# A change to a kernel

A Trainium2 kernel in raw Bass. Each change is traced through the code before it is run; then its result is given, and at the end why.

## The inputs

The reference program's inputs, by name, type and shape:

~~~text
dense_ctx: float32 [2048, 16]
ids: int32 [2048, 39]
tbl_0: float32 [1000, 32]
tbl_1: float32 [125000, 32]
tbl_2: float32 [12500, 32]
tbl_3: float32 [1250, 32]
tbl_4: float32 [1000, 32]
tbl_5: float32 [1250, 32]
tbl_6: float32 [125000, 32]
tbl_7: float32 [125000, 32]
tbl_8: float32 [1250, 32]
tbl_9: float32 [1250, 32]
tbl_10: float32 [1000, 32]
tbl_11: float32 [125000, 32]
tbl_12: float32 [1250, 32]
tbl_13: float32 [1000, 32]
tbl_14: float32 [125000, 32]
tbl_15: float32 [125000, 32]
tbl_16: float32 [1000, 32]
tbl_17: float32 [125000, 32]
tbl_18: float32 [1250, 32]
tbl_19: float32 [12500, 32]
tbl_20: float32 [1250, 32]
tbl_21: float32 [1250, 32]
tbl_22: float32 [1250, 32]
tbl_23: float32 [12500, 32]
tbl_24: float32 [12500, 32]
tbl_25: float32 [1250, 32]
tbl_26: float32 [1000, 32]
tbl_27: float32 [1250, 32]
tbl_28: float32 [1000, 32]
tbl_29: float32 [1000, 32]
tbl_30: float32 [12500, 32]
tbl_31: float32 [1250, 32]
tbl_32: float32 [12500, 32]
tbl_33: float32 [1250, 32]
tbl_34: float32 [1000, 32]
tbl_35: float32 [1000, 32]
tbl_36: float32 [1000, 32]
tbl_37: float32 [1250, 32]
tbl_38: float32 [1250, 32]
W_top1: float32 [208, 512]
b_top1: float32 [512]
W_top2: float32 [512, 256]
b_top2: float32 [256]
W_top3: float32 [256, 1]
L0_rec_W1: float32 [1521, 128]
L0_rec_W2: float32 [2496, 128]
~~~

## The kernel

This version passes the check below. Parts that the changes do not touch are left out, as marked.

~~~python
import itertools
from contextlib import ExitStack
import concourse.bass as bass
from concourse import mybir
F32 = mybir.dt.float32
BF16 = mybir.dt.bfloat16
I16 = mybir.dt.int16
I32 = mybir.dt.int32
ALU = mybir.AluOpType
ACT = mybir.ActivationFunctionType
P = 128
F = 39
D = 32
Q = 4
HID = 64
HALF_HID = HID // 2
FIN1 = 64
CONV2 = 128
B = 2048
TILES = B // P
CHUNKS = 2 * TILES
PAIRS = TILES // 2
PLACES = 32
HALF = PLACES // 2
SAMPLES = HALF * Q
SLICE = HALF * D
COLS = Q * SLICE
THIRDS = 3
ROWS = THIRDS * F
PRODUCTS = [(0, 4), (0, 1), (0, 2), (1, 2), (0, 3), (1, 3), (2, 3)]
STEPS = len(PRODUCTS)
LAST = STEPS - 1
FH = -(-F // 2)
SLOT = 32
TOP = F - SLOT
F1A = -(-F // 4)
F1B = -(-TOP // 4)
F1 = F1A + F1B
GS = HID + F
GM = 2 * F
GROUPS = [3, 3, 2]
SPREAD = 2 * sum(GROUPS[:2])
DENSE = 16
HOT = [0, 4, 10, 13, 16, 26]
ORDER = HOT + [f for f in range(F) if f not in HOT]
N_HOT = len(HOT)
N_HOT_1000 = 6
HOT_P = 125
HOT_C = [8 if n < N_HOT_1000 else 10 for n in range(N_HOT)]
HALF_B = B // 2
LOOKUPS = 2 * N_HOT
ONES_BEFORE = list(itertools.accumulate([0] + HOT_C + HOT_C))
INDICES = 8
TABLES = 5
RAW_WORDS = max(HOT_C) * D
PART_WORDS = 3 * RAW_WORDS
RAW_AT = (N_HOT - TABLES) * PART_WORDS
TURNED_FREE = LOOKUPS - 3
ONES_PLACE = [j % 3 if j < LOOKUPS - 1 else 0 for j in range(LOOKUPS)]
ONES_LAST = [max((i for i in range(j) if ONES_PLACE[i] == ONES_PLACE[j]), default=None) for j in range(LOOKUPS)]
PARTS = [slice(0, 19), slice(19, 32), slice(32, F)]
T1 = 512
T2 = 256
ROTATION = [(0, 0, 0), (1, 2, 5), (4, 10, 12), (15, 19, 18)]
LEFT, = set(range(1, F // 2 + 1)) - {min((ROTATION[v][g] - ROTATION[u][g]) % F, (ROTATION[u][g] - ROTATION[v][g]) % F)
                                     for u, v in PRODUCTS if v < 4 for g in range(THIRDS)}
ROTATION.append((0, LEFT))
COPIES = len(ROTATION)
AGAIN = max(r for rs in ROTATION for r in rs)
XROWS = F + AGAIN
BANKS = 2
PAIR = [(0, 2), (1, 3)]
RING = 4
AHEAD = 3
NEMB = 2
COPY_USES = [[t for t, uv in enumerate(PRODUCTS) if u in uv] for u in range(COPIES)]
LOAD_ORDER = sorted(range(COPIES), key=lambda u: COPY_USES[u][0])
EARLY = {(0, 0): (0, 32), (0, 1): (0, 32), (0, 2): (0, 32), (4, 0): (0, 32), (4, 1): (0, 13),
         (1, 0): (0, 30), (1, 1): (0, 30), (1, 2): (0, 26)}
SPILL_AT = [LOAD_ORDER[1], LOAD_ORDER[3], LOAD_ORDER[4]]
def since(count, first):
    return count >= first
N_FIN = FH * CONV2 + F1 * FIN1 + F1B * FIN1
N_MLP = 2 * T1 + T1 // P * T2 + T1 // P + 2 * (T2 // P)
def build(nc, dense, ids, hot_ids, hot_rows, stack_c, tables, pairs, finals, layers, xt, hot_t, hot_kept_rows, y_out):
    with ExitStack() as ctx:
        def sb(name, shape, dt):
            return ctx.enter_context(nc.sbuf_tensor(name, shape, dt))
        def sem(name):
            return ctx.enter_context(nc.semaphore(name))
        ids_tile = [sb(f"ids_tile{u}", [P, F], I32) for u in range(2)]
        emb = [sb(f"emb{u}", [P, F * D], F32) for u in range(NEMB)]
        turned = sb("turned", [P, 2, PLACES, GS], F32)
        gst = [turned[:, u] for u in range(2)]
        copies = sb("copies", [P, 2 * COPIES - 1, COLS], F32)
        x_copy = [[copies[0:ROWS, 4 * s + u if u < 4 else 8, :] for s in range(2 if u < 4 else 1)] for u in range(COPIES)]
        blocks = sb("blocks", [P, 2 * RING, SLICE], F32)
        xdiag = sb("xdiag", [P, HALF, GM], F32)
        arena = sb("arena", [P, (FH + F1) * 2 * P], F32)
        gram2 = arena[:, 0:FH * 2 * P].rearrange("p (h b) -> p h b", h=FH)
        gram1 = arena[:, FH * 2 * P:].rearrange("p (h b) -> p h b", h=F1)
        weights = sb("weights", [P, N_FIN + N_MLP], F32)
        ends = list(itertools.accumulate([0, FH * CONV2, F1 * FIN1, F1B * FIN1, T1, T1, T1 // P * T2, T1 // P, T2 // P, T2 // P]))
        w_fin2, w_fin1, w_swapped, wt1a, wt1b, wt2, bias1, bias2, wt3 = [weights[:, a:b] for a, b in zip(ends, ends[1:])]
        w_fin2 = w_fin2.rearrange("p (h n) -> p h n", h=FH)
        w_fin1 = w_fin1.rearrange("p (h n) -> p h n", h=F1)
        w_swapped = w_swapped.rearrange("p (h n) -> p h n", h=F1B)
        wt2 = wt2.rearrange("p (m n) -> p m n", m=T1 // P)
        w_pairs = sb("w_pairs", [P, STEPS, HID + HALF_HID], F32)
        hid_high = sb("hid_high", [P, 512], F32)
        fin_half = sb("fin_half", [FIN1, P], F32)
        z_conv2 = sb("z_conv2", [P, P], F32)
        z_rest = sb("z_rest", [FIN1 + DENSE, P], F32)
        dense_rows = sb("dense_rows", [P, TILES // 4, P], F32)
        act1 = sb("act1", [P, T1 // P, P], F32)
        act2 = sb("act2", [P, T2 // P, P], F32)
        y_col = sb("y_col", [P, TILES], F32)
        rows = sb("rows", [P, 2, TILES // 2, N_HOT, D], F32)
        row_number = sb("row_number", [P, 18], F32)
        stack = sb("stack", [P, D], BF16)
        w_mirrored = xdiag[:, :, :].rearrange("p a b -> p (a b)")[0:ROWS, 0:STEPS * (HID + HALF_HID)].rearrange("p (t k) -> p t k", t=STEPS)
        tables_at = [copies[0:HOT_P, a:a + 2, :].rearrange("p a b -> p (a b)") for a in (2, 6)]
        table_words = [tables_at[n // TABLES][:, n % TABLES * PART_WORDS:n % TABLES * PART_WORDS + 3 * HOT_C[n] * D] for n in range(N_HOT)]
        hot_table = [table_words[n].rearrange("p (c s d) -> p s c d", c=HOT_C[n], s=3) for n in range(N_HOT)]
        upper = [table_words[n].bitcast(BF16).rearrange("p (c s d h) -> p c (s d) h", s=3, c=HOT_C[n], h=2)[:, :, :, 1] for n in range(N_HOT)]
        hot_raw = [tables_at[1][:, RAW_AT + n * RAW_WORDS:RAW_AT + n * RAW_WORDS + HOT_C[n] * D].rearrange("p (c d) -> p c d", d=D) for n in range(N_HOT)]
        some = blocks[:, :, :].rearrange("p a b -> p (a b)").bitcast(I16)
        hot_index = [some[:, j % INDICES * HALF_B:(j % INDICES + 1) * HALF_B] for j in range(LOOKUPS)]
        turned_words = turned[:, :, :, :].rearrange("p u r f -> p (u r f)")
        ones_places = [arena[0:HOT_P, :], copies[0:HOT_P, 4:6, :].rearrange("p a b -> p (a b)"), turned_words[0:HOT_P, :]]
        hot_ones = [ones_places[ONES_PLACE[j]][:, 0:HOT_C[j % N_HOT] * HALF_B // 2].bitcast(BF16).rearrange("p (c n) -> p c n", c=HOT_C[j % N_HOT])
                    for j in range(LOOKUPS)]
        hot_in = turned_words[:, 0:N_HOT * TILES].bitcast(I32)
        hot_narrow = turned_words[:, N_HOT * TILES:2 * N_HOT * TILES].bitcast(I16)[:, 0:N_HOT * TILES]
        staged = [act1[:, :, :].rearrange("p a b -> p (a b)").bitcast(BF16)[0:3 * D, :], hid_high[0:3 * D, :].bitcast(BF16)]
        hidden = ctx.enter_context(nc.psum_tensor("hidden", [P, 2, BANKS, 512], F32))
        sums = ctx.enter_context(nc.psum_tensor("sums", [P, 4, 512], F32))
        gram = sums[:, 0:2, :]
        fin = sums[:, 2, :]
        misc = sums[:, 3, :]
        fin_conv2 = fin[:, 0:P]
        fin_final1 = fin[:, P:2 * P]
        outs2 = fin[:, 2 * P:4 * P].rearrange("p (m b) -> p m b", m=T2 // P)
        outs1 = misc[:, :].rearrange("p (m b) -> p m b", m=T1 // P)
        ids_loaded = [sem(f"ids_loaded{u}") for u in range(2)]
        gathered = [[sem(f"gathered{u}_{s}") for s in range(len(PARTS))] for u in range(NEMB)]
        hot_in_loaded = sem("hot_in_loaded")
        hot_cast = sem("hot_cast")
        hot_stored = sem("hot_stored")
        hot_consts_loaded = sem("hot_consts_loaded")
        hot_raw_loaded = [sem(f"hot_raw_loaded{n}") for n in range(N_HOT)]
        hot_unpacked = sem("hot_unpacked")
        hot_index_loaded = [sem(f"hot_index_loaded{n}") for n in range(INDICES)]
        hot_split = sem("hot_split")
        ones_ready = sem("ones_ready")
        hot_looked = sem("hot_looked")
        hot_staged = sem("hot_staged")
        hot_summed = sem("hot_summed")
        hot_copied = sem("hot_copied")
        hot_first = sem("hot_first")
        hot_kept = [sem(f"hot_kept{m}") for m in range(2)]
        hot_rows_loaded = [sem(f"hot_rows_loaded{u}") for u in range(2)]
        w1_loaded = sem("w1_loaded")
        fin_loaded = sem("fin_loaded")
        fin_weights = sem("fin_weights")
        mlp_loaded = sem("mlp_loaded")
        w_ready = sem("w_ready")
        dense_loaded = sem("dense_loaded")
        cleared = sem("cleared")
        xt_ready = sem("xt_ready")
        spilled_first = [sem(f"spilled_first{u}") for u in range(2)]
        spilled = [sem(f"spilled{u}") for u in range(2)]
        copied = [[sem(f"copied{u}_{s}") for s in range(len(x_copy[u]))] for u in range(COPIES)]
        multiplied = sem("multiplied")
        strides = sem("strides")
        hid_pairs = sem("hid_pairs")
        hid_sorted = sem("hid_sorted")
        hid_turned = sem("hid_turned")
        last_sorted = sem("last_sorted")
        xdiag_ready = sem("xdiag_ready")
        gram_filled = sem("gram_filled")
        gram_out = sem("gram_out")
        gram2_out = sem("gram2_out")
        fin_done = sem("fin_done")
        fin_half_out = sem("fin_half_out")
        fin_out = sem("fin_out")
        l1_done = sem("l1_done")
        l1_act = sem("l1_act")
        l2_done = sem("l2_done")
        l2_act = sem("l2_act")
# ... lines 191 to 195 left out
        SPILLS = 2 * len(PARTS) - 1
        N_GROUPS = len(GROUPS)
        PAIRS_A_CHUNK = STEPS * BANKS
        PAIRS_A_TILE = 2 * PAIRS_A_CHUNK
        GATHERS = F - N_HOT
        def pairs_done(chunk, t, bank):
            return PAIRS_A_CHUNK * chunk + BANKS * t + bank + 1
        def strides_of(tile):
            sums, layers = 2 * THIRDS, 2 * 2
            return PAIRS_A_TILE + N_GROUPS * (1 if tile == 0 else 2) + (sums if tile else 0) + (layers if since(tile, 2) else 0)
        def strides_until(tile):
            return sum(strides_of(t) for t in range(tile))
        def gram_places(k, chunk, j):
            n = GROUPS[j] * Q
            col = k % 2 * HALF * Q + 2 * sum(GROUPS[:j]) * Q + k // 2 * P
            group = hidden[:, j] if chunk == CHUNKS - 1 and j < 2 else gram
            return slice(col, col + 2 * n), group[:, :, 0:n * F].rearrange("p u (b i) -> p i u b", i=F)
        def late(chunk, j):
            return chunk == CHUNKS - 1 or chunk == CHUNKS - 2 and j == N_GROUPS - 1
        def gathers(tile, s):
            part = PARTS[s]
            return (part.stop - max(part.start, N_HOT)) * (tile // 2 + 1)
        def hot_loads(tile):
            return tile // 2 + tile % 2
        def loads_done(u, tile, k):
            early = len([w for w, _ in EARLY if w == u]) if k == 0 or len(x_copy[u]) == 1 else 0
            return 16 * (early + len(ROTATION[u]) * (tile + 1 if len(x_copy[u]) == 2 else 2 * tile + k + 1))
        @block.sync
        def _(sp):
# ... lines 225 to 230 left out
            sp.wait_ge(hot_stored, 16)
            def index(j):
                if j >= INDICES:
                    sp.wait_ge(ones_ready, ONES_BEFORE[j - INDICES + 1])
                h = j // N_HOT
                sp.dma_start(hot_index[j], hot_t[j % N_HOT, h * HALF_B:(h + 1) * HALF_B].partition_broadcast(P)
                             ).then_inc(hot_index_loaded[j % INDICES], 16)
            def load_hot_rows(tile):
                u = tile % 2
                if since(tile, 2):
                    sp.wait_ge(xt_ready, tile - 1)
                    sp.wait_ge(spilled_first[u], 16 * 2 * (tile // 2))
                    sp.wait_ge(spilled[u], 16 * SPILLS * (tile // 2))
                if tile in (1, TILES // 2):
                    sp.wait_ge(hot_kept[tile // (TILES // 2)], 16)
                sp.dma_start(emb[u][:, 0:N_HOT * D], hot_kept_rows[tile]).then_inc(hot_rows_loaded[u], 16)
            def next_ids(p, u):
                sp.wait_ge(gathered[u][len(PARTS) - 1], 16 * gathers(2 * p + u, len(PARTS) - 1))
                sp.dma_start(ids_tile[u][:, :], ids_t[bass.ds(2 * p + 2 + u, 1)].rearrange("o p f -> (o p) f")
                             ).then_inc(ids_loaded[u], 16)
            def spill(p, u, some=range(len(PARTS))):
                tile = 2 * p + u
                if since(tile, 2) and 0 in some:
                    for v in range(COPIES):
                        for k in range(2):
                            if k or len(x_copy[v]) == 2:
                                sp.wait_ge(copied[v][k % len(x_copy[v])], loads_done(v, tile - 2, k))
                for s in some:
                    part = PARTS[s]
                    if s < len(PARTS) - 1:
                        sp.wait_ge(gathered[u][s], 16 * gathers(tile, s))
                    if s == 0 and tile:
                        sp.wait_ge(hot_rows_loaded[u], 16 * hot_loads(tile))
                    elif s == 0:
                        sp.wait_ge(hot_first, N_HOT)
                    if s == len(PARTS) - 1:
                        sp.wait_ge(spilled_first[u], 16 * 2 * (p + 1))
                        sp.dma_start(xt[u, F:F + AGAIN, :, :].rearrange("f h n -> (f h n)").rearrange("(a b) -> a b", a=16),
                                     xt[u, 0:AGAIN, :, :].rearrange("f h n -> (f h n)").rearrange("(a b) -> a b", a=16)
                                     ).then_inc(spilled[u], 16)
                        sp.wait_ge(gathered[u][s], 16 * gathers(tile, s))
                    for h in range(2):
                        sp.dma_start(
                            xt[u, part, h, :].rearrange("f (s d) -> s f d", d=D),
                            emb[u][h::2, part.start * D:part.stop * D].rearrange("s (f d) -> s f d", d=D),
                        ).then_inc(spilled[u] if s else spilled_first[u], 16)
                if tile + 2 < TILES and len(PARTS) - 1 in some:
                    next_ids(p, u)
                if tile and tile + 1 < TILES and len(PARTS) - 1 in some:
                    load_hot_rows(tile + 1)
            def load_copies(p, u, k):
                chunk = 4 * p + 2 * u + k
                if k == 0:
                    sp.wait_ge(spilled[u], 16 * SPILLS * (p + 1))
                for v in LOAD_ORDER:
                    if v in SPILL_AT and k == 1 and chunk // 2 + 1 < TILES:
                        spill((chunk // 2 + 1) // 2, 1 - u, [SPILL_AT.index(v)])
                    load_copy(p, u, k, v)
            def load_copy(p, u, k, v):
                chunk = 4 * p + 2 * u + k
                ahead = len(x_copy[v])
                if since(chunk, ahead):
                    sp.wait_ge(multiplied, pairs_done(chunk - ahead, COPY_USES[v][-1], BANKS - 1))
                elif v == 4:
                    sp.wait_ge(cleared, 3)
                elif chunk == 1 or v in (2, 3):
                    sp.wait_ge(hot_looked, LOOKUPS)
                for g, r in enumerate(ROTATION[v]):
                    skip = EARLY[v, g][1] if chunk == 0 and (v, g) in EARLY else 0
                    sp.dma_start(x_copy[v][k % ahead][g::THIRDS, :][skip:F],
                                 xt[u, r + skip:r + F, k, :]).then_inc(copied[v][k % ahead], 16)
            def load_early():
                sp.wait_ge(spilled_first[0], 16 * 2)
                sp.wait_ge(spilled[0], 16 * 2)
                sp.wait_ge(cleared, 3)
                for (v, g), (first, last) in EARLY.items():
                    r = ROTATION[v][g]
                    sp.dma_start(x_copy[v][0][g::THIRDS, :][first:last],
                                 xt[0, r + first:r + last, 0, :]).then_inc(copied[v][0], 16)
            def first_tile():
                for j in range(LOOKUPS):
                    index(j)
                    if j == 3:
                        sp.dma_start(ids_tile[1][:, :], ids_t[1]).then_inc(ids_loaded[1], 16)
                    if j == INDICES:
                        sp.dma_start(weights[:, 0:N_FIN], finals).then_inc(fin_loaded, 16)
                    if j == INDICES + 1:
                        sp.dma_start(weights[:, N_FIN:], layers).then_inc(mlp_loaded, 16)
                spill(0, 0, range(len(PARTS) - 1))
                load_early()
                spill(0, 0, [len(PARTS) - 1])
                sp.wait_ge(spilled[0], 16 * SPILLS)
                for v in LOAD_ORDER:
                    load_copy(0, 0, 0, v)
                load_hot_rows(1)
                for v in LOAD_ORDER:
                    load_copy(0, 0, 1, v)
                spill(0, 1)
            for tile in range(TILES):
                p, u = tile // 2, tile % 2
                if tile == 0:
                    first_tile()
                    continue
                load_copies(p, u, 0)
                load_copies(p, u, 1)
            sp.wait_ge(y_copied, TILES)
            sp.dma_start(y_out, y_col[:, :]).then_inc(stored, 16)
            sp.wait_ge(stored, 16)
        @block.gpsimd
        def _(pool):
            def gather(u, f):
                s = [part.start <= f < part.stop for part in PARTS].index(True)
                pool.indirect_dma_start(
                    out=emb[u][:, f * D:(f + 1) * D], out_offset=None, in_=tables[f],
                    in_offset=bass.IndirectOffsetOnAxis(ap=ids_tile[u][:, f:f + 1], axis=0),
                ).then_inc(gathered[u][s], 16)
            pool.wait_ge(ids_loaded[0], 16)
            for f in range(N_HOT, F):
                gather(0, f)
            pool.wait_ge(ids_loaded[1], 16)
            for f in range(N_HOT, F):
                gather(1, f)
            for tile in range(2, TILES):
                u = tile % 2
                pool.wait_ge(ids_loaded[u], 16 * (tile // 2 + 1))
                pool.wait_ge(xt_ready, tile - 1)
                pool.wait_ge(spilled[u], 16 * SPILLS * (tile // 2))
                for at, f in enumerate(range(N_HOT, F)):
                    if at:
                        pool.wait_ge(strides, strides_until(tile - 2) + 1 + at * strides_of(tile - 2) // GATHERS)
                    gather(u, f)
        @block.tensor
        def _(pe):
            def hidden_step(k, chunk, t):
                if t == 0 and since(chunk, 2):
                    pe.wait_ge(hid_turned, 2 * chunk - 2)
                for bank in range(BANKS):
                    pe.wait_ge(multiplied, pairs_done(chunk, t, bank))
                    for c in range(2):
                        at = 2 * ((PAIRS_A_CHUNK * k + BANKS * t + bank) % RING) + c
                        mm = nc.tensor.matmul(hidden[64 * c:64 * c + 64, k % 2, bank, :],
                                              w_pairs[0:ROWS, t, bank * HALF_HID:bank * HALF_HID + HID],
                                              blocks[0:ROWS, at, :], start=(t == 0), stop=(t == LAST))
                        if c == 0:
                            mm.then_inc(strides, 1)
                    mm.then_inc(hid_pairs, 1)
            def gram_group(k, chunk, j):
                if j == 0:
                    pe.wait_ge(hid_turned, 2 * chunk + 2)
                    if chunk == 0:
                        pe.wait_ge(hot_copied, LOOKUPS)
                if j in (0, 2):
                    pe.wait_ge(xdiag_ready, 2 * chunk + 1 + j // 2)
# ... lines 384 to 402 left out
            def final_sums(tile, u, j):
                if j == 0:
                    if tile == TILES - 1:
                        pe.wait_ge(gram_out, N_GROUPS * (CHUNKS - 1))
                        pe.wait_ge(gram2_out, N_GROUPS + 1)
                    else:
                        pe.wait_ge(gram_out, 2 * N_GROUPS * (tile + 1))
                    if since(tile, 1):
# ... lines 411 to 415 left out
                for n in range(first, n_all * (j + 1) // 3):
                    if n == FH and tile == TILES - 1:
                        pe.wait_ge(gram_out, 2 * N_GROUPS * (tile + 1))
                    if n < FH:
                        for c in range(2):
                            part = slice(64 * c, 64 * c + 64)
                            mm = nc.tensor.matmul(fin_conv2[part, :], w_fin2[:, n, part], gram2[:, n, cols],
                                                  start=(n == 0), stop=(n == FH - 1))
                    else:
                        h = n - FH
                        c = h % 2
# ... lines 427 to 447 left out
            def layer2(tile):
                pe.wait_ge(l1_act, tile + 1)
                for m in range(T2 // P):
                    for c in range(T1 // P):
                        for half in range(2):
                            at = m * P + 64 * half
                            mm = nc.tensor.matmul(outs2[64 * half:64 * half + 64, m, :], wt2[:, c, at:at + 64], act1[:, c, :],
                                                  start=(c == 0), stop=(c == T1 // P - 1))
                        if c == 1 and tile < TILES - 2:
                            mm.then_inc(strides, 1)
                mm.then_inc(l2_done, 1)
            def layer3(tile):
                pe.wait_ge(l2_act, tile + 1)
                for c in range(T2 // P):
                    for half in range(2):
                        part = slice(64 * half, 64 * half + 64)
                        mm = nc.tensor.matmul(misc[part, 0:1], act2[:, c, part], wt3[:, c:c + 1],
                                              start=(c == 0), stop=(c == T2 // P - 1))
                mm.then_inc(y_done, 1)
# ... lines 467 to 482 left out
            def add_parts(j):
                pe.wait_ge(hot_staged, j + 1)
                if j >= 4:
                    pe.wait_ge(hot_copied, j - 3)
                for t in range(TILES // 2):
                    mm = nc.tensor.matmul(sums[:, j % 4, t * D:(t + 1) * D], staged[j % 2][:, t * P:(t + 1) * P],
                                          stack[0:3 * D, :], start=True, stop=True)
                mm.then_inc(hot_summed, 1)
            pe.wait_ge(hot_consts_loaded, 32)
            for j in range(LOOKUPS):
                look_up(j)
                if j:
                    add_parts(j - 1)
            add_parts(LOOKUPS - 1)
            pe.wait_ge(w_ready, 1)
            def pair_body(p, first):
# ... lines 499 to 535 left out
        def _(act):
            def sort_hidden(k, chunk):
                if since(chunk, 1):
                    act.wait_ge(hid_turned, 2 * chunk - 1)
                for bank in range(1 if chunk == CHUNKS - 1 else BANKS):
                    act.wait_ge(hid_pairs, pairs_done(chunk, LAST, bank))
                    for c in range(2):
                        q, other = 2 * c + bank, 2 * c + 1 - bank
                        op = nc.scalar.activation(hid_high[32 * q:32 * q + 32, :],
                                                  hidden[32 * other:32 * other + 32, k % 2, bank, :], ACT.Copy)
                op.then_inc(hid_sorted, 1)
                act.wait_ge(hid_sorted, 2 * chunk + 1)
                if chunk == CHUNKS - 1:
                    act.wait_ge(hid_pairs, pairs_done(chunk, LAST, BANKS - 1))
                for q in (1, 3):
                    rows = slice(32 * q, 32 * q + 32)
                    op = nc.scalar.activation(hidden[rows, k % 2, 0, :], hidden[rows, k % 2, 1, :], ACT.Copy)
                op.then_inc(hid_sorted, 1)
            def spread_x(k, tile, chunk, part):
                places = slice(0, SPREAD) if part == 0 else slice(SPREAD, HALF)
                if part == 0 and k % 2 == 0:
                    act.wait_ge(xt_ready, tile + 1)
                if since(chunk, 1):
                    act.wait_ge(gram_filled, N_GROUPS * (chunk - 1) + 2 + part)
                for q in range(Q):
                    rows = slice(32 * q, 32 * q + 32)
                    op = nc.scalar.activation(
                        xdiag[rows, places, q % 2 * F:(q % 2 + 1) * F],
                        gst[k // 2][rows, 2 * places.start + k % 2:2 * places.stop:2, HID:GS], ACT.Copy)
                op.then_inc(xdiag_ready, 1)
            def gram_copy(k, tile, chunk, j):
                act.wait_ge(gram_filled, N_GROUPS * chunk + j + 1)
                if k % 2 == 0 and j == 0 and since(tile, 2):
                    act.wait_ge(fin_done, tile - 1)
                cols, g = gram_places(k, chunk, j)
                def copy(out, i, rows, last_copy=False):
                    op = nc.scalar.activation(out[:, :, cols].rearrange("p h (u b) -> p h u b", u=2), g[rows, i], ACT.Copy)
                    if last_copy:
                        op.then_inc(gram_out, 1)
# ... lines 575 to 577 left out
                for c in range(4):
                    rows = slice(c * SLOT, (c + 1) * SLOT)
                    copy(gram1[rows, 0:len(range(c, F, 4))], slice(c, F, 4), slice(HID, HID + SLOT))
                    rows = slice(c * SLOT, c * SLOT + TOP)
                    copy(gram1[rows, F1A:F1A + len(range(c, TOP, 4))], slice(SLOT + c, F, 4),
                         slice(HID + SLOT, GS), last_copy=(c == 3))
            def fin_half_copy(tile):
                act.wait_ge(fin_done, tile + 1)
                nc.scalar.activation(fin_half[:, :], fin_final1[64:128, :], ACT.Copy).then_inc(fin_half_out, 1)
            def relu1(tile):
                act.wait_ge(l1_done, tile + 1)
                for m in range(T1 // P):
                    op = nc.scalar.activation(act1[:, m, :], outs1[:, m, :], ACT.Relu, bias=bias1[:, m:m + 1])
                op.then_inc(l1_act, 1)
            def relu2(tile):
                act.wait_ge(l2_done, tile + 1)
                for m in range(T2 // P):
                    op = nc.scalar.activation(act2[:, m, :], outs2[:, m, :], ACT.Relu, bias=bias2[:, m:m + 1])
                op.then_inc(l2_act, 1)
            def pair_body(p, first):
                for k in range(4):
                    chunk, tile, done = 4 * p + k, 2 * p + k // 2, 2 * p - 2 + k // 2
                    for t in range(STEPS):
                        if t == LAST:
                            sort_hidden(k, chunk)
                            if chunk == CHUNKS - 1:
                                fin_half_copy(TILES - 2)
                        if t in (2, 4, 6) and (k or not first):
                            gram_copy((k - 1) % 4, 2 * p + (k - 1) // 2, chunk - 1, t // 2 - 1)
                        if k % 2 == 0 and not first and t == 4:
                            relu1(done)
                        if k == 1 and not first and t == LAST:
                            fin_half_copy(2 * p - 1)
                        if k == 3 and p < PAIRS - 1 and t == LAST:
                            fin_half_copy(2 * p)
                        if k % 2 == 0 and not first and t == LAST:
                            relu2(done)
                        if t in (4, 6):
                            spread_x(k, tile, chunk, t // 2 - 2)
            act.dma_start(row_number[:, :], hot_rows).then_inc(hot_consts_loaded, 16)
            act.dma_start(stack[:, :], stack_c).then_inc(hot_consts_loaded, 16)
            def load_table(n):
                act.dma_start(hot_raw[n], tables[n].rearrange("(p c) d -> p c d", c=HOT_C[n])).then_inc(hot_raw_loaded[n], 16)
            def unpack(n):
                act.wait_ge(hot_raw_loaded[n], 16)
                nc.scalar.activation(hot_table[n][:, 0], hot_raw[n], ACT.Copy).then_inc(hot_unpacked, 1)
            def stage(j):
                act.wait_ge(hot_looked, j + 1)
                if j >= 2:
                    act.wait_ge(hot_summed, j - 1)
                nc.scalar.activation(staged[j % 2], hidden[0:3 * D, j % 2].rearrange("p b c -> p (b c)"),
                                     ACT.Copy).then_inc(hot_staged, 1)
            def copy_rows(j):
                n, h = j % N_HOT, j // N_HOT
                act.wait_ge(hot_summed, j + 1)
                if h == 0:
                    nc.scalar.activation(emb[0][:, n * D:(n + 1) * D], sums[:, j % 4, 0:D], ACT.Copy).then_inc(hot_first, 1)
                skip = 0 if h else 1
                nc.scalar.activation(rows[:, h, skip:TILES // 2, n, :],
                                     sums[:, j % 4, skip * D:TILES // 2 * D].rearrange("p (t d) -> p t d", d=D), ACT.Copy).then_inc(hot_copied, 1)
            def keep(h):
                act.wait_ge(hot_copied, N_HOT * (h + 1))
                skip = 0 if h else 1
                act.dma_start(hot_kept_rows[h * TILES // 2 + skip:(h + 1) * TILES // 2].rearrange("t p n -> p t n"),
                              rows[:, h, skip:].rearrange("p t n d -> p t (n d)")).then_inc(hot_kept[h], 16)
            for n in range(N_HOT):
                load_table(n)
            for n in range(3):
                unpack(n)
            act.dma_start(dense_rows[:, :, :], dense).then_inc(dense_loaded, 16)
            for j in range(LOOKUPS):
                stage(j)
                if j == N_HOT + 1:
                    keep(0)
                if j:
                    copy_rows(j - 1)
                if j + 3 < N_HOT:
                    unpack(j + 3)
            copy_rows(LOOKUPS - 1)
            keep(1)
            act.wait_ge(cleared, 3)
            pair_body(0, True)
            act.wait_ge(mlp_loaded, 16)
            for p in range(1, PAIRS):
                pair_body(p, False)
            gram_copy(3, TILES - 1, CHUNKS - 1, 0)
            gram_copy(3, TILES - 1, CHUNKS - 1, 1)
            gram_copy(3, TILES - 1, CHUNKS - 1, 2)
            fin_half_copy(TILES - 1)
            relu1(TILES - 1)
            relu2(TILES - 1)
        @block.vector
        def _(dve):
            def turn_x(p, u):
                tile = 2 * p + u
                for s in range(len(PARTS)):
                    dve.wait_ge(gathered[u][s], 16 * gathers(tile, s))
                if tile:
                    dve.wait_ge(hot_rows_loaded[u], 16 * hot_loads(tile))
                else:
                    dve.wait_ge(hot_first, N_HOT)
                if since(tile, 2):
                    dve.wait_ge(gram_filled, 2 * N_GROUPS * (tile - 1))
                nc.vector.transpose(gst[u][:, :, HID:GS].rearrange("p r f -> p f r"),
                                    emb[u][:, :].rearrange("p (f d) -> p f d", d=D)).then_inc(xt_ready, 1)
            def two_slices(tile, bank):
                return tile[:, :].rearrange("p (c b n) -> p c b n", c=2, b=BANKS)[:, :, bank, :]
            def multiply(p, k, t):
                chunk = 4 * p + k
                u, v = PRODUCTS[t]
                for w in (u, v):
                    if COPY_USES[w][0] == t:
                        dve.wait_ge(copied[w][k % len(x_copy[w])], loads_done(w, 2 * p + k // 2, k % 2))
                for bank in range(BANKS):
                    n = PAIRS_A_CHUNK * k + BANKS * t + bank
                    if since(chunk, 1) or n >= RING:
                        dve.wait_ge(hid_pairs, pairs_done(chunk, t, bank) - RING)
                    at = 2 * (n % RING)
                    a, b = x_copy[u][k % len(x_copy[u])], x_copy[v][k % len(x_copy[v])]
                    if chunk >= CHUNKS - 2:
                        op = nc.vector.tensor_tensor(blocks[0:ROWS, at:at + 2, :], two_slices(a, bank),
                                                     two_slices(b, bank), ALU.mult)
                    else:
                        for c, q in enumerate(PAIR[bank]):
                            cols = slice(q * SLICE, (q + 1) * SLICE)
                            op = nc.vector.tensor_tensor(blocks[0:ROWS, at + c, :], a[:, cols], b[:, cols], ALU.mult)
                    op.then_inc(multiplied, 1)
            def copy_gram2(chunk, j):
                dve.wait_ge(gram_filled, N_GROUPS * chunk + j + 1)
                cols, g = gram_places(chunk % 4, chunk, j)
                nc.vector.tensor_copy(gram2[0:HID, :, cols].rearrange("p h (u b) -> p h u b", u=2), g[0:HID, 0:F:2])
                nc.vector.tensor_copy(gram2[HID:P, 0:FH - 1, cols].rearrange("p h (u b) -> p h u b", u=2),
                                      g[0:HID, 1:F:2]).then_inc(gram2_out, 1)
            def relu(tile, done, sums_of, bias, out, ready):
                dve.wait_ge(done, tile + 1)
                for m in range(len(sums_of)):
                    op = nc.vector.tensor_scalar(out[:, m, :], sums_of[m], bias[:, m:m + 1], 0.0, ALU.add, ALU.max)
                op.then_inc(ready, 1)
            def sort_last(k, chunk):
                dve.wait_ge(hid_turned, 2 * chunk - 1)
                dve.wait_ge(hid_pairs, pairs_done(chunk, LAST, 1))
                for q in (1, 3):
                    op = nc.vector.tensor_copy(hid_high[32 * q:32 * q + 32, :], hidden[32 * q - 32:32 * q, k % 2, 1, :])
                op.then_inc(last_sorted, 1)
            def turn_hidden(k, chunk):
                if chunk == CHUNKS - 1:
                    dve.wait_ge(last_sorted, 1)
                for high in (1, 0):
                    dve.wait_ge(hid_sorted, 2 * chunk + 2 - high)
                    if high and since(chunk, 4):
                        dve.wait_ge(gram_filled, N_GROUPS * (chunk - 3))
                    source = hid_high[:, :] if high else hidden[:, k % 2, 0, :]
                    nc.vector.transpose(gst[k // 2][:, k % 2::2, high * HALF_HID:high * HALF_HID + HALF_HID],
                                        source.rearrange("p (r d) -> p r d", d=D)).then_inc(hid_turned, 1)
            def dense_copy(tile):
                at = tile % 4 * 32
                nc.vector.tensor_scalar(z_rest[FIN1:FIN1 + DENSE, :], dense_rows[at:at + DENSE, tile // 4, :],
                                        1.0, None, ALU.mult).then_inc(fin_out, 1)
            def final_copy(tile):
                if tile == TILES - 1:
                    dense_copy(tile)
                dve.wait_ge(fin_half_out, tile + 1)
                nc.vector.tensor_tensor(z_rest[0:FIN1, :], fin_final1[0:FIN1, :], fin_half[:, :],
                                        ALU.add).then_inc(fin_out, 1)
                nc.vector.tensor_scalar(z_conv2[:, :], fin_conv2, 1.0, None, ALU.mult).then_inc(fin_out, 1)
                if tile < TILES - 1:
                    dense_copy(tile)
            def y_copy(tile):
                dve.wait_ge(y_done, tile + 1)
                nc.vector.tensor_scalar(y_col[:, bass.ds(tile, 1)], misc[:, 0:1], 1.0, None,
                                        ALU.mult).then_inc(y_copied, 1)
            nc.vector.memset(arena[:, (FH - 1) * 2 * P:], 0.0).then_inc(cleared, 1)
            dve.wait_ge(hot_in_loaded, 16)
            nc.vector.tensor_copy(hot_narrow, hot_in).then_inc(hot_cast, 1)
            nc.vector.memset(x_copy[4][0], 0.0).then_inc(cleared, 1)
            dve.wait_ge(w1_loaded, 32)
            nc.vector.tensor_tensor(w_pairs[0:ROWS, :, :], w_pairs[0:ROWS, :, :], w_mirrored, ALU.add).then_inc(w_ready, 1)
            dve.wait_ge(w_ready, 1)
            nc.vector.memset(xdiag[:, :, :], 0.0).then_inc(cleared, 1)
            def split(n):
                dve.wait_ge(hot_unpacked, n + 1)
                parts = upper[n].rearrange("p c (s d) -> p s c d", s=3)
                nc.vector.tensor_tensor(hot_table[n][:, 1], hot_table[n][:, 0], parts[:, 0], ALU.subtract).then_inc(hot_split, 1)
                dve.wait_ge(hot_split, 2 * n + 1)
                nc.vector.tensor_tensor(hot_table[n][:, 2], hot_table[n][:, 1], parts[:, 1], ALU.subtract).then_inc(hot_split, 1)
            def indices_to_ones(j):
                n = j % N_HOT
                dve.wait_ge(hot_index_loaded[j % INDICES], 16 * (j // INDICES + 1))
                if ONES_LAST[j] is not None:
                    dve.wait_ge(hot_looked, ONES_LAST[j] + 1)
                at = 0 if HOT_C[n] == 8 else 8
                for c in range(HOT_C[n]):
                    nc.vector.tensor_scalar(hot_ones[j][:, c, :], hot_index[j][0:HOT_P, :],
                                            row_number[0:HOT_P, at + c:at + c + 1], None, ALU.is_equal).then_inc(ones_ready, 1)
            dve.wait_ge(cleared, 3)
            dve.wait_ge(hot_consts_loaded, 32)
            split(0)
            split(1)
            for j in range(LOOKUPS):
                indices_to_ones(j)
                if j + 2 < N_HOT:
                    split(j + 2)
            def add_swapped():
                dve.wait_ge(fin_loaded, 16)
                nc.vector.tensor_tensor(w_fin1[:, F1A - F1B:F1A, :], w_fin1[:, F1A - F1B:F1A, :], w_swapped[:, :, :],
                                        ALU.add).then_inc(fin_weights, 1)
            def pair_body(p, first, last_pair):
                for k in range(4):
                    done = 2 * p - 2 + k // 2
                    for t in range(STEPS):
                        if t == 0 and (k or not first):
                            turn_hidden((k - 1) % 4, 4 * p + k - 1)
                        of, step = (k, t + AHEAD) if t + AHEAD < STEPS else (k + 1, t + AHEAD - STEPS)
                        if step == 0 and of % 2 == 0 and not (last_pair and of == 4):
                            turn_x(p + of // 4, of // 2 % 2)
                        if not (last_pair and of == 4):
                            multiply(p, of, step)
                        if t == 1 and k % 2 == 0 and not first:
                            final_copy(done)
                        if t == 3 and k % 2 and not first:
                            y_copy(done)
                        if t == 0 and k == 3 and first:
                            add_swapped()
            dve.wait_ge(ones_ready, ONES_BEFORE[LOOKUPS])
            for t in range(2):
                multiply(0, 0, t)
            dve.wait_ge(hot_looked, TURNED_FREE)
            turn_x(0, 0)
            multiply(0, 0, 2)
            dve.wait_ge(dense_loaded, 16)
            pair_body(0, True, False)
            for p in range(1, PAIRS - 1):
# ... lines 810 to 823 left out
def layouts(W1, W2, W_top1, b_top1, W_top2, b_top2, W_top3, dense):
    import numpy as np
    order = [32 * (2 * h + q) + 2 * (2 * sum(GROUPS[:j]) + r) + k for k in range(2) for j in range(len(GROUPS))
             for h in range(2) for r in range(2 * GROUPS[j]) for q in range(2)]
    numbers = np.full((P, 18), -1, "float32")
    for at, c in (0, 8), (8, 10):
        numbers[0:HOT_P, at:at + c] = np.arange(HOT_P * c).reshape(HOT_P, c)
    stack = np.zeros((P, D), "bfloat16")
    stack[0:3 * D] = np.tile(np.eye(D), (3, 1))
    w1 = W1.reshape(F, F, HID + FIN1)[ORDER][:, ORDER]
    W2 = W2.reshape(F, HID, CONV2)[ORDER].reshape(F * HID, CONV2)
    pairs = np.zeros((2, ROWS, STEPS, HID + HALF_HID), "float32")
    for t, (u, v) in enumerate(PRODUCTS):
        for g in range(min(len(ROTATION[u]), len(ROTATION[v]))):
            for i in range(F):
                a, b = (i + ROTATION[u][g]) % F, (i + ROTATION[v][g]) % F
                for side, row in enumerate([w1[a, b], w1[b, a]][0:1 if a == b else 2]):
                    pairs[side, THIRDS * i + g, t, 0:HID] = row[0:HID]
                    pairs[side, THIRDS * i + g, t, HID:] = row[0:HALF_HID]
# ... lines 843 to 847 left out
    for c in range(4):
        n, n_top = len(range(c, F, 4)), len(range(c, TOP, 4))
        fin1[c * SLOT:(c + 1) * SLOT, 0:n] = w1_fin[c::4, 0:SLOT].transpose(1, 0, 2)
        fin1[c * SLOT:c * SLOT + TOP, F1A:F1A + n_top] = w1_fin[SLOT + c::4, SLOT:F].transpose(1, 0, 2)
# ... lines 852 to 860 left out
    rows[:, 0:DENSE] = dense.reshape(TILES // 4, 4, P, DENSE)[:, :, order].transpose(1, 3, 0, 2)
    return order, {"hot_rows": numbers, "stack": stack, "pairs": pairs, "finals": np.ascontiguousarray(finals),
                   "layers": np.ascontiguousarray(layers), "dense_rows": rows.reshape(P, TILES // 4, P)}
def kernel(**inputs):
# ... lines 865 to 873 left out
    d = {n: nc.dram_tensor(n, a.shape, mybir.dt.from_np(a.dtype), kind="ExternalInput").ap()
         for n, a in arrays.items()}
    y = nc.dram_tensor("out_y", (P, TILES), F32, kind="ExternalOutput").ap()
    xt = nc.dram_tensor("xt", (2, XROWS, 2, SAMPLES * D), F32, kind="Internal").ap()
    hot_t = nc.dram_tensor("hot_t", (N_HOT, B), I16, kind="Internal").ap()
    hot_kept_rows = nc.dram_tensor("hot_kept_rows", (TILES, P, N_HOT * D), F32, kind="Internal").ap()
# ... lines 880 to 886 left out
~~~

## The check

Each version is built for the chip and then run in the instruction-level simulator with its race detector on. The run must end, and the outputs must be finite and agree with the reference within bounds. A version can fail by a data race, a semaphore race, a deadlock, NaN or inf, wrong values, a read of memory that it has not written, or a refusal by the build. The simulator fills memory that was never written with NaN and refuses most reads of bytes that still belong to an earlier tile. The race detector takes semaphore waits and drains, with what follows from them, as order. Queue order serves between TensorE's matmuls and transposes, except in the row-tile case below; on another engine it does not order a compute instruction's write after an earlier compute instruction's read, whatever the distance. It also counts as data races, when nothing orders them, two engines on one PSUM bank and 32-partition quadrant, reads included; two matmuls from different row tiles of one tiling mode into one bank and quadrant; and two Pool instructions in which different Q7 cores both read or both write the same 16 partitions, the cores being counted from each operand's start partition. A wait on an engine's compute instruction covers its earlier compute instructions. Most reads of SBUF or PSUM bytes last written under another tensor's name are refused, padding included.

## Change 1, to the kernel above

~~~diff
--- before.py
+++ after.py
@@ -55,8 +55,9 @@
 RAW_WORDS = max(HOT_C) * D
 PART_WORDS = 3 * RAW_WORDS
 RAW_AT = (N_HOT - TABLES) * PART_WORDS
-TURNED_FREE = LOOKUPS - 3
-ONES_PLACE = [j % 3 if j < LOOKUPS - 1 else 0 for j in range(LOOKUPS)]
+TURNED_FREE = LOOKUPS - 1
+ONES_PLACE = [j if j < 3 else 0 if j % 2 else 2 for j in range(LOOKUPS)]
+GATHERED_BY = [5 + 5 * j // 2 if j >= 2 else 0 for j in range(LOOKUPS)]
 ONES_LAST = [max((i for i in range(j) if ONES_PLACE[i] == ONES_PLACE[j]), default=None) for j in range(LOOKUPS)]
 PARTS = [slice(0, 19), slice(19, 32), slice(32, F)]
 T1 = 512
@@ -614,8 +615,6 @@
                             relu2(done)
                         if t in (4, 6):
                             spread_x(k, tile, chunk, t // 2 - 2)
-            act.dma_start(row_number[:, :], hot_rows).then_inc(hot_consts_loaded, 16)
-            act.dma_start(stack[:, :], stack_c).then_inc(hot_consts_loaded, 16)
             def load_table(n):
                 act.dma_start(hot_raw[n], tables[n].rearrange("(p c) d -> p c d", c=HOT_C[n])).then_inc(hot_raw_loaded[n], 16)
             def unpack(n):
@@ -640,10 +639,15 @@
                 skip = 0 if h else 1
                 act.dma_start(hot_kept_rows[h * TILES // 2 + skip:(h + 1) * TILES // 2].rearrange("t p n -> p t n"),
                               rows[:, h, skip:].rearrange("p t n d -> p t (n d)")).then_inc(hot_kept[h], 16)
+            load_table(0)
+            act.dma_start(row_number[:, :], hot_rows).then_inc(hot_consts_loaded, 16)
+            act.dma_start(stack[:, :], stack_c).then_inc(hot_consts_loaded, 16)
+            load_table(1)
+            load_table(2)
             for n in range(N_HOT):
-                load_table(n)
-            for n in range(3):
                 unpack(n)
+                if n + 3 < N_HOT:
+                    load_table(n + 3)
             act.dma_start(dense_rows[:, :, :], dense).then_inc(dense_loaded, 16)
             for j in range(LOOKUPS):
                 stage(j)
@@ -651,8 +655,6 @@
                     keep(0)
                 if j:
                     copy_rows(j - 1)
-                if j + 3 < N_HOT:
-                    unpack(j + 3)
             copy_rows(LOOKUPS - 1)
             keep(1)
             act.wait_ge(cleared, 3)
@@ -765,6 +767,12 @@
                 dve.wait_ge(hot_index_loaded[j % INDICES], 16 * (j // INDICES + 1))
                 if ONES_LAST[j] is not None:
                     dve.wait_ge(hot_looked, ONES_LAST[j] + 1)
+                before = 0
+                for s, part in enumerate(PARTS):
+                    many = part.stop - max(part.start, N_HOT)
+                    if before < GATHERED_BY[j] <= before + many:
+                        dve.wait_ge(gathered[0][s], 16 * (GATHERED_BY[j] - before))
+                    before += many
                 at = 0 if HOT_C[n] == 8 else 8
                 for c in range(HOT_C[n]):
                     nc.vector.tensor_scalar(hot_ones[j][:, c, :], hot_index[j][0:HOT_P, :],
~~~

### Trace

1. The hunks in order.
 - Constants: `TURNED_FREE` goes from 9 to 11, `ONES_PLACE` is redrawn over the three places (arena, copies slots 4 and 5, turned), and `GATHERED_BY` is new.
 - ScalarE, first removal: the `row_number` and `stack` loads leave the head of the queue.
 - ScalarE, addition: table 0, the two constants, tables 1 and 2, then `unpack(n)` with `load_table(n + 3)`. This touches `hot_raw`, `hot_table`, `hot_raw_loaded`, `hot_unpacked` and `hot_consts_loaded`.
 - ScalarE, second removal: `unpack(j + 3)` leaves the lookup loop.
 - VectorE: `indices_to_ones(j)` gains a wait on `gathered[0][s]`.

2. Places. LOOKUPS = 12. The new `ONES_PLACE` is 0,1,2,0,2,0,2,0,2,0,2,0, and `ONES_LAST` follows as None,None,None,0,2,3,4,5,6,7,8,9. For j = 3, `dve.wait_ge(hot_looked, ONES_LAST[j] + 1)` waits for 1; for j = 4 it waits for 3; for j = 11 it waits for 10. Each wait covers the lookup that last read that place. Lookup j - 2 needs ones already written by VectorE before j, and the staging before it has no printed dependence on ones j, so the narrower ring of two places leaves no printed cycle. The body of `look_up` is left out.

3. Is `turned` free when `turn_x(0, 0)` writes it? The last place-2 user is j = 10. `dve.wait_ge(hot_looked, TURNED_FREE)` asks for 11, which means lookups 0 to 10. That covers j = 10, and j = 11 is in the arena. The old value of 9 would not have covered it, so this constant moved with its cause.

4. Sizes and first writes. All `HOT_C` are 8, so one set of ones is 8 * 1024 / 2 = 4096 words. `turned` has 2 * 32 * 103 = 6592 words. The arena memset starts at 19 * 256 = 4864, above the ones. Slots 4 and 5 of `copies` are 4096 words and are now used by j = 1 alone. The loads of those slots (chunk 1) wait for `hot_looked` 12. `hot_in` and `hot_narrow` also sit in `turned`, but j = 2 still uses it first, after an index load which SP issues behind `hot_stored` 16. No place is too small or reused too soon.

5. ScalarE queue. The order is load 0, constants, loads 1 and 2, unpack 0, load 3, unpack 1, load 4, unpack 2, load 5, unpacks 3 to 5. `unpack(n)` waits for `hot_raw_loaded[n]` at 16, and that load is always issued earlier: unpack 3 comes after load 3. Each n has its own semaphore.
 Could an early unpack overwrite raw rows? In `tables_at[1]`, table 5 fills words 0 to 767 and raw tables fill 768 to 2303. Tables 0 to 4 fill 3840 of the 4096 words of `tables_at[0]`. They are disjoint.

6. Waits tied to the moved unpacks. VectorE `split(n)` waits for `hot_unpacked` n + 1; unpacks still increment in order 0 to 5 and now wait on nothing but loads. `hot_consts_loaded` receives 32 in all and is waited for at 32 by VectorE and TensorE. The removed `unpack(j + 3)` for j = 0, 1, 2 is replaced by unpacks 3, 4 and 5 before `stage(0)`. No increment is lost.

7. The added VectorE wait. Parts hold 19 - 6 = 13, 13 and 7 gathers, 33 in total. `GATHERED_BY` for j = 2..11 is 10, 12, 15, 17, 20, 22, 25, 27, 30, 32.
 - j = 2: before = 0, 10 <= 13, so `dve.wait_ge(gathered[0][0], 160)`, and j = 3 waits for 192. The full count is 208.
 - j = 4: before = 13, so `gathered[0][1]` at 16 * 2 = 32. j = 5..8 ask for 64, 112, 144 and 192 of 208.
 - j = 9: before = 26, so `gathered[0][2]` at 16. j = 10 and 11 ask for 64 and 96 of 112.
 Every one of the ten waits asks for less than the part's full count.

8. Can those waits hang? Pool issues `gather(0, f)` for f = 6..38 after `ids_loaded[0]` alone, and none of these gathers waits for VectorE. The load of `ids_tile[0]` is in left-out lines, but the passing code gathers from it. SP's `index(j)` waits for ones only from j = 8 onward, and `ids_tile[1]` goes at j = 3. The last wait, for 96 of 112, is reachable, so no cycle is printed.

9. What can satisfy a partial wait? Pool's loop
 `for f in range(N_HOT, F): gather(0, f)`
 has no wait between gathers, and each does `.then_inc(gathered[u][s], 16)`. Thirteen DMAs can be in flight on `gathered[0][0]` while VectorE waits for 160. The Trainium skill's DMA page says each of the SDMA engines posts its own +1 as it finishes, that engines finish independently, and that with two DMAs in flight on one semaphore a wait can pass on the later one's early increments. So 160 may come from ten whole gathers, or from parts of all thirteen. Gathers 11 to 13 are not ordered after this wait: Pool never waits for VectorE here.

10. Does it matter that no data depends on the wait? The bytes of `emb[0]` are read later by `turn_x(0, 0)`, which waits for the full 208, 208 and 112, and by the spills, which also wait in full. So no stale read follows, and values would stay right. But the check names the semaphore race on its own: a wait that different increments can meet. That is the state of each of these ten waits, whatever they protect.

11. Compare the printed DMA waits elsewhere. `gathered` is otherwise waited for at `16 * gathers(...)`, the whole count issued so far. `spilled_first` is apart from `spilled`. `load_early` waits for `spilled[0]` at 32 when only two DMAs on it have been issued, the third part's being issued after it by the same SP queue. `hot_raw_loaded` is one per table, and `hot_index_loaded` slots are reused only after `ones_ready`. The partial wait on `strides` counts increments from TensorE matmuls, which complete in program order, so that one is not the same case. The new waits are the only printed ones that stop in the middle of a batch of DMAs in flight.

12. Weighing. Places, sizes, table order and `turn_x(0, 0)` close by the lines quoted, and no data access loses its order. The fault to expect is the first partial wait, `gathered[0][0]` at 160 for j = 2, with up to thirteen unordered gathers able to meet it; it is present on every schedule by construction. The forecast is a semaphore race. The remaining chance lies in the check treating one Pool queue's increments as ordered.

Verdict before the run: it fails with a semaphore race (chance of passing: 14 in 100).

### Result

The version failed with a semaphore race.

~~~text
SemaphoreRace: DVE (I-9660) waits for semaphore $102 gathered0_0 >= 160, which can be met by Pool (I-1124) (incremented it to 16), Pool (I-1127) (incremented it to 32), Pool (I-1130) (incremented it to 48), Pool (I-1133) (incremented it to 64), Pool (I-1136) (incremented it to 80), Pool (I-1139) (incremented it to 96), Pool (I-1142) (incremented it to 112), Pool (I-1145) (incremented it to 128), Pool (I-1148) (incremented it to 144), Pool (I-1151) (incremented it to 160) and also by Pool (I-1133) (incremented it to 64), Pool (I-1136) (incremented it to 80), Pool (I-1139) (incremented it to 96), Pool (I-1142) (incremented it to 112), Pool (I-1145) (incremented it to 128), Pool (I-1148) (incremented it to 144), Pool (I-1151) (incremented it to 160), Pool (I-1154) (incremented it to 176), Pool (I-1157) (incremented it to 192), Pool (I-1160) (incremented it to 208): on hardware the wait may 
~~~

## Trying a fix

Steps 7 and 9 found it: j = 2 asks `gathered0_0` for 160, met by the gathers counted to 160 or, as the message's second list shows, by later ones up to 208. All ten waits need whole-part counts; rounding up keeps the pacing without new semaphores or Pool waits.

~~~diff
--- before.py
+++ after.py
@@ -772,5 +772,5 @@
                     many = part.stop - max(part.start, N_HOT)
                     if before < GATHERED_BY[j] <= before + many:
-                        dve.wait_ge(gathered[0][s], 16 * (GATHERED_BY[j] - before))
+                        dve.wait_ge(gathered[0][s], 16 * many)
                     before += many
                 at = 0 if HOT_C[n] == 8 else 8
~~~

The waits become 208 for j = 2 and 3, 208 for j = 4 to 8, and 112 for j = 9 to 11, so every tile 0 gather of a part is counted. Tile 2's gathers wait for `xt_ready`, after these waits. The gathers need no ones, so no cycle is printed; at least `GATHERED_BY[j]` gathers still precede set j. The main remaining risk is a second fault in the redrawn places, involving left-out `look_up` lines. Chance of passing: 89 in 100.

The patched version passed the check.

The run confirms that whole-part waits end the semaphore race; the patched version was not run on a chip. The patch cures the fault but gives up finer pacing: the ten thresholds become three, 13, 26 and 33 gathers, and seven waits repeat an earlier one. "All ten waits need whole-part counts" is too strong: one semaphore per gather, with a wait on each, should end the race too (not run). "So no cycle is printed" leans on the left-out `ids_tile[0]` load.

## Why change 1 failed

The deciding rule is on the DMA page of the Trainium skill: DMAs in flight on one semaphore fill each other's count. Before the change, `indices_to_ones` had no wait on `gathered`.

On a chip the early pass is real by that page, but it spoils nothing: `turn_x` and `spill` wait for every gather of the part before reading `emb[0]`, and the ones computed behind the wait read no gathered bytes. Only the pacing would shift (not run).

The trace in hindsight. Step 9 decided it, with the counts of step 7: ten waits, each below the part's 208, 208 or 112. Step 10 rightly kept the semaphore race apart from stale data. The message settles the doubt left in step 12: the check does not take one Pool queue's DMA increments as ordered. Steps 2 and 8 leaned on left-out lines (`look_up`, the load of `ids_tile[0]`). The patched version keeps the new places and `TURNED_FREE`, which supports steps 3 and 4 in the simulator.

To carry over. When a wait is added on a semaphore that several DMAs in flight share, compare its value with the total those DMAs will add: below that total, it does not say which of them finished, even if all were issued from one queue and nothing reads their data behind the wait. A DMA whose increment is ordered after the wait, or after the increments that the wait counts, stays out of that total, as tile 2's gathers do here.
